# A change to a kernel

A Trainium2 kernel in Tile for eight cores. Each change is traced through the code before it is run; then its result is given, and at the end why.

## The inputs

From the reference program:

~~~python
kernel_name = 'mk_adaln_d1_jaxref_r8_544310'
~~~

The reference program's inputs, by name, type and shape, before any split over the cores:

~~~text
L0_attn_hidden_states: bfloat16 [8, 512, 128]
L0_attn_ln1_g: bfloat16 [128]
L0_attn_ln1_b: bfloat16 [128]
L0_attn_ln2_g: bfloat16 [128]
L0_attn_ln2_b: bfloat16 [128]
L0_attn_q_U: bfloat16 [128, 16, 48]
L0_attn_q_V: bfloat16 [16, 48, 8]
L0_attn_q_b: bfloat16 [16, 8]
L0_attn_k_U: bfloat16 [128, 16, 48]
L0_attn_k_V: bfloat16 [16, 48, 8]
L0_attn_k_b: bfloat16 [16, 8]
L0_attn_v_U: bfloat16 [128, 16, 48]
L0_attn_v_V: bfloat16 [16, 48, 8]
L0_attn_v_b: bfloat16 [16, 8]
L0_attn_out_U: bfloat16 [128, 96]
L0_attn_out_V: bfloat16 [96, 128]
L0_attn_out_b: bfloat16 [128]
L0_attn_fc1_U: bfloat16 [128, 64]
L0_attn_fc1_V: bfloat16 [64, 512]
L0_attn_fc1_b: bfloat16 [512]
L0_attn_fc2_U: bfloat16 [512, 64]
L0_attn_fc2_V: bfloat16 [64, 128]
L0_attn_fc2_b: bfloat16 [128]
L0_ffn_norm_weight: bfloat16 [128]
L0_ffn_router_w: bfloat16 [8, 128]
L0_ffn_sw1: bfloat16 [128, 512]
L0_ffn_sb1: bfloat16 [512]
L0_ffn_sw2: bfloat16 [512, 128]
L0_ffn_sb2: bfloat16 [128]
L0_ffn_ew1: bfloat16 [8, 128, 512]
L0_ffn_eb1: bfloat16 [8, 512]
L0_ffn_ew2: bfloat16 [8, 512, 128]
L0_ffn_eb2: bfloat16 [8, 128]
L0_c: bfloat16 [8, 128]
L0_wmod: bfloat16 [128, 768]
~~~

## The kernel

This version passes the check below.

~~~python
import contextlib
from concourse import mybir, bass
F = mybir.dt.float32
B = mybir.dt.bfloat16
R = mybir.dt.float32r
I32 = mybir.dt.int32
A = mybir.ActivationFunctionType
OP = mybir.AluOpType
AX = mybir.AxisListType
CORES = ("core_a", "core_b", "hbm")
NEG = -1.0e30
P = 128
NT = 4
def input_shard_spec():
    return {
        "L0_attn_hidden_states": (CORES, None, None),
        "L0_c": (CORES, None),
    }
def kernel(tc, ins, outs):
    nc = tc.nc
    g = lambda n: ins["L0_" + n]
    with (
        tc.sbuf_pool(name="per", bufs=1) as per,
        tc.sbuf_pool(name="wk", bufs=2) as wk,
        contextlib.ExitStack() as stack,
    ):
        ps0 = tc.psum_pool(name="ps0", bufs=2)
        ps = ps0.__enter__()
        dma = [nc.sync, nc.scalar, nc.gpsimd]
        def T(shape, dt, name):
            return per.tile(shape, dt, name=name)
        ccol = T([P, 1], B, "ccol")
        nc.scalar.dma_start(out=ccol[:], in_=g("c").rearrange("a p -> p a"))
        wmod = T([P, 768], B, "wmod")
        nc.scalar.dma_start(out=wmod[:], in_=g("wmod")[:, :])
        nc.scalar.preload_act_table_set("natural_log_exp_and_others")
        x_bf = T([P, NT, P], B, "x_bf")
        nc.sync.dma_start(out=x_bf[:], in_=g("attn_hidden_states")[0].rearrange("(n p) d -> p n d", p=P))
        U = {}
        V = {}
        for w in "kqv":
            U[w] = T([P, 768], B, "U" + w)
            V[w] = T([P, 6, 8], B, "V" + w)
        ldU = lambda w, e: e.dma_start(out=U[w][:], in_=g("attn_%s_U" % w).rearrange("d h r -> d (h r)"))
        ldV = lambda w, e: e.dma_start(out=V[w][:], in_=g("attn_%s_V" % w).rearrange("h r e -> (h r) e").rearrange("(p j) e -> p j e", j=6))
        ldU("k", nc.sync)
        ldV("k", nc.sync)
        ldU("q", nc.sync)
        ldV("q", nc.sync)
        prmA = T([4, P], B, "prmA")
        for r0, nm in ((0, "attn_k_b"), (1, "attn_q_b")):
            nc.sync.dma_start(out=prmA[r0:r0 + 1, :], in_=g(nm)[:, :].rearrange("h e -> (h e)").rearrange("(a p) -> a p", p=P))
        nc.sync.dma_start(out=prmA[2:3, :], in_=g("attn_ln1_g").rearrange("(a p) -> a p", p=P))
        nc.sync.dma_start(out=prmA[3:4, :], in_=g("attn_ln1_b").rearrange("(a p) -> a p", p=P))
        ldU("v", nc.sync)
        ldV("v", nc.sync)
        outU = T([P, 96], B, "outU")
        nc.sync.dma_start(out=outU[:], in_=g("attn_out_U")[:, :])
        outV = T([96, P], B, "outV")
        nc.sync.dma_start(out=outV[:], in_=g("attn_out_V")[:, :])
        prm = T([64, P], B, "prm")
        r = 0
        rows = {}
        for nm, n in (("attn_v_b", 1), ("attn_ln2_g", 1), ("attn_ln2_b", 1), ("attn_fc1_b", 4), ("ffn_norm_weight", 1),
                      ("ffn_sb1", 4), ("ffn_eb1", 32), ("ffn_router_w", 8)):
            ap = g(nm)
            src = ap[:, :] if len(ap.shape) == 2 else ap
            if len(ap.shape) == 1:
                src = ap.rearrange("(a p) -> a p", p=P)
            elif nm == "ffn_eb1":
                src = ap.rearrange("e (c p) -> (e c) p", p=P)
            elif nm == "attn_v_b":
                src = ap[:, :].rearrange("h e -> (h e)").rearrange("(a p) -> a p", p=P)
            nc.sync.dma_start(out=prm[r:r + n, :], in_=src)
            rows[nm] = r
            r += n
        nrows = r
        brow = T([1, 2, P], B, "brow")
        nc.sync.dma_start(out=brow[:, 0, :], in_=g("attn_out_b").rearrange("(a p) -> a p", a=1))
        nc.sync.dma_start(out=brow[:, 1, :], in_=g("attn_fc2_b").rearrange("(a p) -> a p", a=1))
        f1U = T([P, 64], B, "f1U")
        nc.sync.dma_start(out=f1U[:], in_=g("attn_fc1_U")[:, :])
        f1V = T([64, 512], B, "f1V")
        nc.sync.dma_start(out=f1V[:], in_=g("attn_fc1_V")[:, :])
        f2U = T([P, 4, 64], B, "f2U")
        nc.sync.dma_start(out=f2U[:], in_=g("attn_fc2_U").rearrange("(c p) r -> p c r", p=P))
        f2V = T([64, P], B, "f2V")
        nc.sync.dma_start(out=f2V[:], in_=g("attn_fc2_V")[:, :])
        eb2 = T([9, P], B, "eb2")
        nc.sync.dma_start(out=eb2[0:8, :], in_=g("ffn_eb2")[:, :])
        nc.sync.dma_start(out=eb2[8:9, :], in_=g("ffn_sb2").rearrange("(a p) -> a p", a=1))
        w1 = T([P, 9, 512], B, "w1")
        w2 = T([P, 9, 4, P], B, "w2")
        onesb = T([P, P], B, "onesb")
        nc.vector.memset(onesb[:], 1.0)
        zer = T([P, 512], B, "zer")
        nc.vector.memset(zer[:], 0.0)
        ident = T([P, P], B, "ident")
        nc.gpsimd.affine_select(out=ident[:], in_=onesb[:], compare_op=OP.is_equal, fill=0.0, base=0,
                                pattern=[[-1, P]], channel_multiplier=1)
        hm0 = T([P, 16], B, "hm0")
        hmask = T([P, 16], B, "hmask")
        nc.gpsimd.affine_select(out=hm0[:], in_=onesb[:, 0:16], compare_op=OP.is_ge, fill=0.0, base=0,
                                pattern=[[-8, 16]], channel_multiplier=1)
        nc.gpsimd.affine_select(out=hmask[:], in_=hm0[:], compare_op=OP.is_ge, fill=0.0, base=7,
                                pattern=[[8, 16]], channel_multiplier=-1)
        mA = T([P, P], B, "mA")
        nc.gpsimd.affine_select(out=mA[:], in_=zer[:, 0:P], compare_op=OP.is_ge, fill=NEG, base=0,
                                pattern=[[-1, P]], channel_multiplier=1)
        epsc = T([P, 1], F, "epsc")
        nc.vector.memset(epsc[:], 1e-5)
        kmask = T([P, 4], F, "kmask")
        nc.vector.tensor_reduce(kmask[:], hmask[:].rearrange("p (j hh) -> p hh j", j=4), axis=AX.X, op=OP.add)
        identR = T([P, P], R, "identR")
        nc.vector.tensor_copy(identR[:], ident[:])
        Va = T([P, NT, 16, 9], B, "Va")
        comb = T([P, NT, 8], F, "comb")
        cbb = T([P, NT, 9], B, "cbb")
        nhalf = T([P, 4], F, "nhalf")
        st = {}
        def act_rsqrt(out, var, n, tag):
            lv = wk.tile([P, n], F, name="lv" + tag)
            nc.scalar.activation(lv[:], var, A.Ln, bias=epsc[:])
            st["exp"] = nc.scalar.activation(out, lv[:], A.Exp, scale=-0.5)
        def pool_rsqrt(out, var, eps, n, tag):
            v = wk.tile([P, n], F, name="prs" + tag)
            nc.gpsimd.tensor_scalar(v[:], var, eps, None, op0=OP.add)
            return nc.gpsimd.tensor_tensor(out, v[:], nhalf[:, 0:n], op=OP.pow)
        ca = wk.tile([P, 1], F, name="ca")
        nc.vector.scalar_tensor_tensor(ca[:], ccol[:], -1.0, ccol[:], op0=OP.mult, op1=OP.max)
        ce = wk.tile([P, 1], F, name="ce")
        nc.scalar.activation(ce[:], ca[:], A.Exp, scale=-1.0)
        cn = wk.tile([P, 1], F, name="cn")
        nc.vector.scalar_tensor_tensor(cn[:], ccol[:], 0.0, ce[:], op0=OP.is_ge, op1=OP.max)
        cd = wk.tile([P, 1], F, name="cd")
        nc.vector.tensor_scalar(cd[:], ce[:], 1.0, None, op0=OP.add)
        nc.vector.tensor_mul(cn[:], cn[:], ccol[:])
        nc.vector.reciprocal(cd[:], cd[:])
        nc.vector.tensor_mul(cn[:], cn[:], cd[:])
        csil = T([P, P], B, "csil")
        nc.vector.tensor_scalar(csil[:], onesb[:], cn[:], None, op0=OP.mult)
        mod = T([P, 6, P], F, "mod")
        warm_ps = ps.tile([P, 512], F, name="dmy", bufs=1)
        def warm(n):
            for _ in range(n):
                nc.tensor.matmul(warm_ps[:], lhsT=onesb[:], rhs=zer[:], start=True, stop=True)
        pe_pro = tc.manual_schedule(engines={mybir.EngineType.PE})
        pe_pro.__enter__()
        warm(5)
        ups = {}
        def fold_t(w):
            ups[w] = ps.tile([P, 768], B, name="ex")
            for j in range(6):
                nc.tensor.transpose(ups[w][:, j * P:(j + 1) * P], U[w][:].rearrange("d (p j) -> d j p", j=6)[:, j, :], ident[:])
        fold_t("k")
        mps = ps.tile([P, 512], F, name="acc")
        nc.tensor.matmul(mps[:, 0:256], lhsT=csil[:], rhs=wmod[:, 0:256], start=True, stop=True)
        fold_t("q")
        warm(3)
        scA = T([P, P], F, "scA")
        nc.vector.tensor_scalar(scA[:], mps[:, P:2 * P], 1.0, None, op0=OP.add)
        nc.scalar.copy(mod[:, 0, :], mps[:, 0:P])
        def stats(src_of, n, tag):
            st = wk.tile([P, n, 6], F, name="st" + tag)
            mv = wk.tile([P, n, 2], F, name="mv" + tag)
            for i in range(n):
                nc.vector.bn_stats(st[:, i, :], src_of(i))
            for i in range(n):
                nc.vector.bn_aggr(mv[:, i, :], st[:, i, :])
            return mv
        bc = lambda t, n=NT: t.unsqueeze(1).to_broadcast([P, n, P])
        mv = stats(lambda i: x_bf[:, i, :], NT, "x")
        rs = wk.tile([P, NT], F, name="rsx")
        act_rsqrt(rs[:], mv[:, :, 1], NT, "x")
        h = T([P, NT, P], F, "h")
        xn = T([P, NT, P], F, "xn")
        n1 = T([P, NT, P], R, "n1")
        for i in range(NT):
            nc.vector.scalar_tensor_tensor(xn[:, i, :], x_bf[:, i, :], mv[:, i, 0:1], scA[:], op0=OP.subtract, op1=OP.mult)
        for i in range(NT):
            nc.vector.scalar_tensor_tensor(h[:, i, :], xn[:, i, :], rs[:, i:i + 1], mod[:, 0, :], op0=OP.mult, op1=OP.add)
        mv = stats(lambda i: h[:, i, :], NT, "h")
        rs = wk.tile([P, NT], F, name="rsh")
        act_rsqrt(rs[:], mv[:, :, 1], NT, "h")
        nmr = wk.tile([P, NT], F, name="nmrh")
        nc.vector.scalar_tensor_tensor(nmr[:], mv[:, :, 0], -1.0, rs[:], op0=OP.mult, op1=OP.mult)
        for i in range(NT):
            if i % 2:
                nc.scalar.activation(n1[:, i, :], h[:, i, :], A.Identity, bias=nmr[:, i:i + 1], scale=rs[:, i:i + 1])
            else:
                nc.vector.tensor_scalar(n1[:, i, :], h[:, i, :], mv[:, i, 0:1], rs[:, i:i + 1], op0=OP.subtract, op1=OP.mult)
        ISQ = 1.0 / (8.0 ** 0.5)
        Wfv = T([P, P], R, "Wfv")
        vbd = {}
        Wf = {}
        for w in "kqv":
            vbd[w] = T([P, 6, 16, 8], B, "vbd" + w)
            nc.gpsimd.tensor_tensor(vbd[w][:], V[w][:].unsqueeze(2).to_broadcast([P, 6, 16, 8]),
                                    hmask[:].unsqueeze(1).unsqueeze(3).to_broadcast([P, 6, 16, 8]), op=OP.mult)
        nc.gpsimd.memset(Va[:, :, :, 8:9], 1.0)
        nc.gpsimd.memset(cbb[:], 1.0)
        nc.gpsimd.memset(nhalf[:], -0.5)
        def fold(w):
            vb = vbd[w]
            ut = T([P, 768], B, "ut" + w)
            nc.scalar.copy(ut[:], ups[w][:])
            wps = ps.tile([P, 512], F, name="mx")
            for j in range(6):
                nc.tensor.matmul(wps[:, 0:P], lhsT=ut[:, j * P:(j + 1) * P], rhs=vb[:, j, :, :].rearrange("p h e -> p (h e)"),
                                 start=(j == 0), stop=(j == 5))
            Wf[w] = Wfv if w == "v" else T([P, P], R, "Wf" + w)
            nc.scalar.activation(Wf[w][:], wps[:, 0:P], A.Copy, scale=ISQ if w == "q" else 1.0)
        fold("k")
        fold("q")
        cpa = ps.tile([P, 512], B, name="pv", bufs=1)
        nc.tensor.transpose(cpa[:, 0:4], prmA[:], ident[0:4, 0:4])
        colA = T([P, 4], F, "colA")
        nc.vector.tensor_copy(colA[:], cpa[:, 0:4])
        qbs = T([P, 1], F, "qbs")
        nc.vector.tensor_scalar(qbs[:], colA[:, 1:2], ISQ, None, op0=OP.mult)
        kbm = T([P, 4], F, "kbm")
        nc.vector.tensor_scalar(kbm[:], kmask[:], colA[:, 0:1], None, op0=OP.mult)
        warm(6)
        fold_t("v")
        x1T = T([P, 512], R, "x1T")
        xps = [ps.tile([P, 512], F, name="acc") for _ in range(2)]
        for i in (2, 3, 0, 1):
            nc.tensor.matmul(xps[i // 2][:, (i % 2) * P:(i % 2 + 1) * P], lhsT=n1[:, i, :], rhs=identR[:], start=True, stop=True)
        nc.vector.tensor_scalar(x1T[:, 256:512], xps[1][:, 0:256], colA[:, 2:3], colA[:, 3:4], op0=OP.mult, op1=OP.add)
        nc.scalar.activation(x1T[:, 0:256], xps[0][:, 0:256], A.Identity, bias=colA[:, 3:4], scale=colA[:, 2:3])
        warm(2)
        fold("v")
        warm(1)
        pe_pro.__exit__(None, None, None)
        ps0.__exit__(None, None, None)
        psA = stack.enter_context(tc.psum_pool(name="psA", bufs=1, reuse_waits="tile"))
        psB_cm = tc.psum_pool(name="psB", bufs=1, reuse_waits="tile")
        psB = psB_cm.__enter__()
        def ext(dt=F, w=512):
            return psA.tile([P, w], dt, name="oth", bufs=1)
        def sct():
            return psB.tile([P, 2, 512], F, name="sc", bufs=3)
        QT = T([P, 512], R, "QT")
        KT = T([P, 4, 512], R, "KT")
        kps = sct()
        nc.tensor.matmul(kps[:, 0, :], lhsT=Wf["k"][:], rhs=x1T[:], start=True, stop=True)
        qps = sct()
        nc.tensor.matmul(qps[:, 0, :], lhsT=Wf["q"][:], rhs=x1T[:], start=True, stop=True)
        nc.scalar.activation(KT[:, 0, :], kps[:, 0, :], A.Identity, bias=kbm[:, 0:1], scale=kmask[:, 0:1])
        nc.vector.tensor_scalar(QT[:, 256:512], qps[:, 0, 256:512], qbs[:], None, op0=OP.add)
        KF = T([P, 512], F, "KF")
        nc.vector.tensor_scalar(KF[:], kps[:, 0, :], colA[:, 0:1], None, op0=OP.add)
        for hh in range(1, 4):
            nc.gpsimd.tensor_scalar(KT[:, hh, :], KF[:], kmask[:, hh:hh + 1], None, op0=OP.mult)
        nc.gpsimd.dma_start(out=w1[:, 8, :], in_=g("ffn_sw1")[:, :])
        nc.gpsimd.dma_start(out=w2[:, 8, :, :], in_=g("ffn_sw2").rearrange("(c p) o -> p c o", p=P))
        for e2 in range(4):
            nc.gpsimd.dma_start(out=w1[:, 2 * e2:2 * e2 + 2, :], in_=g("ffn_ew1")[2 * e2:2 * e2 + 2].rearrange("e d h -> d e h"))
            nc.gpsimd.dma_start(out=w2[:, 2 * e2:2 * e2 + 2, :, :], in_=g("ffn_ew2")[2 * e2:2 * e2 + 2].rearrange("e (c p) o -> p e c o", p=P))
        nc.vector.tensor_scalar(QT[:, 0:256], qps[:, 0, 0:256], qbs[:], None, op0=OP.add)
        def make_v():
            vps = ext()
            for i in range(NT):
                nc.tensor.matmul(vps[:, i * P:(i + 1) * P], lhsT=x1T[:, i * P:(i + 1) * P], rhs=Wfv[:], start=True, stop=True)
            nc.vector.tensor_copy(Va[:, :, :, 0:8], vps[:].rearrange("p (n h e) -> p n h e", n=NT, h=16))
        col = T([P, 64], F, "col")
        rw = T([P, 8], B, "rw")
        C = lambda nm, k=0: col[:, rows[nm] + k:rows[nm] + k + 1]
        def columns():
            cps = ext(B, 1024)
            nc.tensor.transpose(cps[:, 0:nrows], prm[0:nrows, :], ident[0:nrows, 0:nrows])
            nc.vector.tensor_copy(col[:, 0:nrows], cps[:, 0:nrows])
            nc.gpsimd.tensor_copy(rw[:], col[:, rows["ffn_router_w"]:rows["ffn_router_w"] + 8])
            vbb = st["vbb"] = T([P, P], B, "vbb")
            nc.gpsimd.tensor_scalar(vbb[:], onesb[:], C("attn_v_b"), 1.0, op0=OP.mult, op1=OP.mult)
        ouT = T([96, P], B, "ouT")
        fT = T([64, 5, P], B, "fT")
        Wo = T([P, P], B, "Wo")
        F1 = T([P, 512], B, "F1")
        F2 = T([P, 4, P], B, "F2")
        brows = T([P, 2, P], F, "brows")
        hb = T([P, NT, P], F, "hb")
        def ffold1():
            tps = ext(B, 1024)
            nc.tensor.transpose(tps[0:96, 0:P], outU[:], ident[:])
            nc.tensor.transpose(tps[0:64, P:2 * P], f1U[:], ident[:])
            for cki in range(4):
                nc.tensor.transpose(tps[0:64, (2 + cki) * P:(3 + cki) * P], f2U[:, cki, :], ident[:])
            nc.vector.tensor_copy(ouT[:], tps[0:96, 0:P])
            nc.vector.tensor_copy(fT[:], tps[0:64, P:6 * P].rearrange("p (a b) -> p a b", b=P))
        def ffold2():
            wps = ext()
            nc.tensor.matmul(wps[:, 0:P], lhsT=ouT[:], rhs=outV[:], start=True, stop=True)
            nc.vector.tensor_copy(Wo[:], wps[:, 0:P])
        def ffold3():
            wps = ext()
            nc.tensor.matmul(wps[:], lhsT=fT[:, 0, :], rhs=f1V[:], start=True, stop=True)
            nc.vector.tensor_copy(F1[:], wps[:])
        def ffold4():
            wps = ext()
            for cki in range(4):
                nc.tensor.matmul(wps[:, cki * P:(cki + 1) * P], lhsT=fT[:, 1 + cki, :], rhs=f2V[:], start=True, stop=True)
            nc.vector.tensor_mul(F2[:], wps[:].rearrange("p (a b) -> p a b", b=P), bc(gate["a"][:]))
        scB = T([P, P], F, "scB")
        xg = T([P, NT, P], F, "xg")
        def scale_w2():
            for e in (8, 0, 1, 2, 3, 4, 5, 6, 7):
                nc.gpsimd.tensor_mul(w2[:, e, :, :], w2[:, e, :, :], bc(gate["b"][:]))
                if e == 8:
                    nc.gpsimd.tensor_mul(eb2[:], eb2[:], gate["b"][0:9, :])
        gate = {}
        def mod_rest():
            mp2 = ext()
            nc.tensor.matmul(mp2[:], lhsT=csil[:], rhs=wmod[:, 256:768], start=True, stop=True)
            nc.vector.tensor_copy(mod[:, 2:6, :], mp2[:].rearrange("p (a b) -> p a b", b=P))
            for nm, i in (("a", 2), ("b", 5)):
                s = T([P, P], F, "gs" + nm)
                nc.gpsimd.tensor_scalar(s[:], mod[:, i, :], 0.0, 2.0, op0=OP.is_ge, op1=OP.mult)
                nc.gpsimd.tensor_scalar(s[:], s[:], -1.0, 1.0, op0=OP.add, op1=OP.mult)
                gt = T([P, P], F, "gate" + nm)
                nc.gpsimd.tensor_mul(gt[:], s[:], mod[:, i, :])
                nc.gpsimd.tensor_scalar(gt[:], gt[:], 0.25, 1.0, op0=OP.max, op1=OP.mult)
                nc.gpsimd.tensor_mul(gt[:], gt[:], s[:])
                gate[nm] = gt
            nc.gpsimd.tensor_scalar(scB[:], mod[:, 4, :], 1.0, 1.0, op0=OP.add, op1=OP.mult)
        def ffold5():
            bps = ext()
            nc.tensor.matmul(bps[:, 0:P], lhsT=st["vbb"][:], rhs=Wo[:], start=True, stop=False, skip_group_check=True)
            nc.tensor.matmul(bps[:, 0:P], lhsT=onesb[0:1, :], rhs=brow[:, 0, :], start=False, stop=True, skip_group_check=True)
            nc.tensor.matmul(bps[:, P:2 * P], lhsT=onesb[0:1, :], rhs=brow[:, 1, :], start=True, stop=True, skip_group_check=True)
            nc.vector.tensor_copy(brows[:], bps[:, 0:2 * P].rearrange("p (a b) -> p a b", b=P))
            nc.gpsimd.tensor_add(hb[:], h[:], bc(brows[:, 0, :]))
            t = T([P, P], F, "gfb")
            nc.gpsimd.tensor_mul(t[:], gate["a"][:], brows[:, 1, :])
            nc.gpsimd.tensor_add(xg[:], x_bf[:], bc(t[:]))
        rj = lambda j: slice(32 * j, 32 * j + 32)
        units = [(3, jp, (hh,)) for hh in range(4) for jp in range(2)]
        units += [(2, jp, (hh,)) for hh in range(4) for jp in range(2)]
        units += [(1, jp, (2 * x, 2 * x + 1)) for x in range(2) for jp in range(2)]
        units += [(0, jp, (0, 1, 2, 3)) for jp in range(2)]
        pTs = {}
        pvt = {}
        def pvtile():
            st["pv"] = psA.tile([P, 512], F, name="pv", bufs=1)
            return st["pv"][:, 0:288].rearrange("p (a h e) -> p a h e", a=2, e=9)
        def warm2(n):
            if 0 in pvt:
                for _ in range(n):
                    nc.tensor.matmul(st["pv"][:, 288:512], lhsT=onesb[:], rhs=zer[:, 0:224], start=True, stop=True, skip_group_check=True)
        def front(u):
            s, jp, hhs = units[u]
            W = (s + 1) * P
            n = len(hhs)
            sc = sct()
            for k, hh in enumerate(hhs):
                for b in range(2):
                    j = 2 * jp + b
                    nc.tensor.matmul(sc[:, b, k * W:(k + 1) * W], lhsT=QT[rj(j), s * P:(s + 1) * P], rhs=KT[rj(j), hh, 0:W],
                                     start=(k == 0), stop=False, skip_group_check=True)
            for k in range(n):
                for b in range(2):
                    nc.tensor.matmul(sc[:, b, (k + 1) * W - P:(k + 1) * W], lhsT=ident[:], rhs=mA[:], start=False, stop=True, skip_group_check=True)
            small = n > 2
            nm = wk.tile([P, 2, n], B if small else F, name="nm%d" % n, bufs=4)
            nc.vector.tensor_reduce(nm[:], sc[:, :, 0:n * W].rearrange("p b (k w) -> p b k w", w=W), axis=AX.X, op=OP.max, negate=True)
            def finish():
                ex = wk.tile([P, 2, n, W], B, name="ex%d" % (n * W), bufs=4)
                if small:
                    for b in range(2):
                        nc.tensor.matmul(sc[:, b, :].rearrange("p (k w) -> p k w", w=W), lhsT=ident[:],
                                         rhs=nm[:, b, :].unsqueeze(2).to_broadcast([P, n, W]), start=False, stop=True, skip_group_check=True)
                    st["exp"] = nc.scalar.activation(ex[:].rearrange("p b n w -> p b (n w)"), sc[:], A.Exp)
                else:
                    for b in range(2):
                        for k in range(n):
                            st["exp"] = nc.scalar.activation(ex[:, b, k, :], sc[:, b, k * W:(k + 1) * W], A.Exp, bias=nm[:, b, k:k + 1])
                pT = wk.tile([P, 2, n, s + 1, P], B, name="pT%d" % (n * W), bufs=6)
                nc.sync.dma_start_transpose(out=pT[:].rearrange("p b n k q -> p (b n k) q"), in_=ex[:].rearrange("p b n w -> p (b n w)"))
                pTs[u] = pT
            return finish
        def back(u):
            s, jp, hhs = units[u]
            G = 0 if s >= 2 else 1
            if G not in pvt:
                pvt[G] = pvtile()
            pT = pTs.pop(u)
            for b in range(2):
                for k, hh in enumerate(hhs):
                    hd = 4 * (2 * jp + b) + hh
                    for kt in range(s + 1):
                        nc.tensor.matmul(pvt[G][:, s % 2, hd, :], lhsT=pT[:, b, k, kt, :], rhs=Va[:, kt, hd, :],
                                         start=(kt == 0), stop=(kt == s), skip_group_check=True)
        def normalise(G):
            ctx = T([P, 2, 16, 8], B, "ctx%d" % G)
            rd = wk.tile([P, 2, 16], F, name="rd")
            nc.vector.reciprocal(rd[:], pvt[G][:, :, :, 8])
            nc.vector.tensor_mul(ctx[:], pvt[G][:, :, :, 0:8], rd[:].unsqueeze(3).to_broadcast([P, 2, 16, 8]))
            return ctx
        G1, G2 = (2, 2), (0, 2)
        fillers = [None, make_v, None, mod_rest, None, columns, None, ffold1, None, ffold2, None, ffold3, None, ffold4, None, ffold5, scale_w2]
        xm = T([P, NT, P], F, "xm")
        x2T = T([P, 512], B, "x2T")
        nT = T([P, 512], B, "nT")
        cbT = T([9, 512], B, "cbT")
        nosync = mybir.DependencyInfo(mybir.DependencyClass.NoSync, mybir.DependencyReason.DATA)
        def mid(G, ctx, oth):
            t0, n = G
            N = n * P
            sl = slice(t0 * P, t0 * P + N)
            tg = slice(t0, t0 + n)
            v2 = lambda t: t.rearrange("p (a b) -> p a b", b=P)
            cp = oth(B, 1024)
            for o in range(n):
                nc.tensor.transpose(cp[:, o * P:(o + 1) * P], ctx[:, o, :, :].rearrange("p h e -> p (h e)"), ident[:])
            cT = wk.tile([P, N], B, name="cT")
            nc.vector.tensor_copy(cT[:], cp[:, 0:N])
            yield
            ap = oth()
            for o in range(n):
                nc.tensor.matmul(ap[:, o * P:(o + 1) * P], lhsT=cT[:, o * P:(o + 1) * P], rhs=Wo[:], start=True, stop=True)
            h2 = wk.tile([P, n, P], F, name="h2")
            nc.vector.tensor_add(h2[:], v2(ap[:, 0:N]), hb[:, tg, :])
            mv2 = stats(lambda o: h2[:, o, :], n, "m")
            rs2 = wk.tile([P, n], F, name="rs2")
            if t0 == 2:
                act_rsqrt(rs2[:], mv2[:, :, 1], n, "m")
                po = None
            else:
                po = pool_rsqrt(rs2[:], mv2[:, :, 1], 1e-5, n, "a")
            xh = wk.tile([P, n, P], F, name="xh")
            xi = nc.gpsimd.tensor_mul(xh[:], h2[:], bc(gate["a"][:], n))
            if po:
                tc.add_manual_dep(xi.ins, po.ins.name, nosync, reason="the root first")
            nc.gpsimd.tensor_add(xh[:], xh[:], xg[:, tg, :])
            yield
            n2 = wk.tile([P, n, P], B, name="n2")
            for o in range(n):
                nc.vector.tensor_scalar(n2[:, o, :], h2[:, o, :], mv2[:, o, 0:1], rs2[:, o:o + 1], op0=OP.subtract, op1=OP.mult)
            tp = oth(B, 1024)
            for o in range(n):
                nc.tensor.transpose(tp[:, o * P:(o + 1) * P], n2[:, o, :], ident[:])
            nc.vector.tensor_scalar(x2T[:, sl], tp[:, 0:N], C("attn_ln2_g"), C("attn_ln2_b"), op0=OP.mult, op1=OP.add)
            yield
            gl = wk.tile([P, 4, N], B, name="gl")
            for c2 in range(2):
                hp = psC.tile([P, 512], F, name="ha", bufs=2)
                for c in (2 * c2, 2 * c2 + 1):
                    o = (c % 2) * N
                    nc.tensor.matmul(hp[:, o:o + N], lhsT=F1[:, c * P:(c + 1) * P], rhs=x2T[:, sl], start=True, stop=True)
                for c in (2 * c2, 2 * c2 + 1):
                    o = (c % 2) * N
                    gi = nc.scalar.activation(gl[:, c, :], hp[:, o:o + N], A.Gelu_apprx_tanh, bias=C("attn_fc1_b", c))
                    tc.add_manual_dep(gi.ins, st["exp"].ins.name, nosync, reason="one table load")
            yield
            mp = oth()
            for c in range(4):
                for o in range(n):
                    nc.tensor.matmul(mp[:, o * P:(o + 1) * P], lhsT=gl[:, c, o * P:(o + 1) * P], rhs=F2[:, c, :], start=(c == 0 and o == 0), stop=(c == 3),
                                     skip_group_check=True)
            nc.vector.tensor_add(xm[:, tg, :], v2(mp[:, 0:N]), xh[:])
            mv3 = stats(lambda o: xm[:, t0 + o, :], n, "m")
            rs3 = wk.tile([P, n], F, name="rs3")
            pool_rsqrt(rs3[:], mv3[:, :, 1], 1e-5, n, "b")
            h3 = wk.tile([P, n, P], F, name="h3")
            for o in range(n):
                nc.vector.scalar_tensor_tensor(h3[:, o, :], xm[:, t0 + o, :], mv3[:, o, 0:1], scB[:], op0=OP.subtract, op1=OP.mult)
            yield
            for o in range(n):
                nc.vector.scalar_tensor_tensor(h3[:, o, :], h3[:, o, :], rs3[:, o:o + 1], mod[:, 3, :], op0=OP.mult, op1=OP.add)
            sq = wk.tile([P, P], F, name="sq")
            ms = wk.tile([P, n], F, name="ms")
            for o in range(n):
                nc.vector.tensor_tensor_reduce(sq[:], h3[:, o, :], h3[:, o, :], 1.0 / 128.0, 1e-8, OP.mult, OP.add, ms[:, o:o + 1])
            rr = wk.tile([P, n], F, name="rr")
            nc.gpsimd.tensor_tensor(rr[:], ms[:], nhalf[:, 0:n], op=OP.pow)
            yield
            nn = wk.tile([P, n, P], B, name="nn")
            for o in range(n):
                nc.vector.tensor_scalar(nn[:, o, :], h3[:, o, :], rr[:, o:o + 1], None, op0=OP.mult)
            tp = oth(B, 1024)
            for o in range(n):
                nc.tensor.transpose(tp[:, o * P:(o + 1) * P], nn[:, o, :], ident[:])
            nc.vector.tensor_scalar(nT[:, sl], tp[:, 0:N], C("ffn_norm_weight"), None, op0=OP.mult)
            yield
            lp = oth()
            for o in range(n):
                nc.tensor.matmul(lp[:, o * 8:o * 8 + 8], lhsT=nT[:, (t0 + o) * P:(t0 + o + 1) * P], rhs=rw[:], start=True, stop=True)
            pr = wk.tile([P, n, 8], F, name="pr")
            nc.scalar.activation(pr[:], lp[:, 0:n * 8].rearrange("p (a b) -> p a b", b=8), A.Tanh, scale=0.5)
            nc.vector.tensor_scalar(pr[:], pr[:], 0.5, 0.5, op0=OP.mult, op1=OP.add)
            m8 = wk.tile([P, n, 8], F, name="m8")
            pm = wk.tile([P, n, 8], F, name="pm")
            for o in range(n):
                nc.vector.max(m8[:, o, :], pr[:, o, :])
                nc.vector.scalar_tensor_tensor(pm[:, o, :], pr[:, o, :], m8[:, o, 1:2], pr[:, o, :], op0=OP.is_ge, op1=OP.mult)
            dn = wk.tile([P, n], F, name="dn")
            nc.vector.tensor_reduce(dn[:], pm[:], axis=AX.X, op=OP.add)
            nc.vector.tensor_scalar(dn[:], dn[:], 1e-6, None, op0=OP.add)
            nc.vector.reciprocal(dn[:], dn[:])
            nc.vector.tensor_mul(cbb[:, tg, 0:8], pm[:], dn[:].unsqueeze(2).to_broadcast([P, n, 8]))
            nc.vector.tensor_mul(comb[:, tg, :], pm[:], dn[:].unsqueeze(2).to_broadcast([P, n, 8]))
            yield
            tp = oth(B, 1024)
            for o in range(n):
                nc.tensor.transpose(tp[0:9, o * P:(o + 1) * P], cbb[:, t0 + o, :], ident[:])
            nc.vector.tensor_copy(cbT[:, sl], tp[0:9, 0:N])
            yield
        acc = T([P, NT, P], F, "moeacc")
        mine = T([P, NT, P], B, "mine")
        seen = set()
        def hidden(e, t0, n):
            N = n * P
            hs = wk.tile([P, 4, 512], B, name="hs", bufs=3)
            bias = lambda c: C("ffn_sb1", c) if e == 8 else C("ffn_eb1", e * 4 + c)
            per_bank = 512 // N
            def step(c0):
                if n == 4:
                    act = c0 != 1
                else:
                    act = c0 == 0 or e % 2 == 0
                hp = psC.tile([P, 512], F, name="ha" if act else "hd", bufs=2 if act else 1)
                for c in range(c0, c0 + per_bank):
                    o = (c - c0) * N
                    nc.tensor.matmul(hp[:, o:o + N], lhsT=w1[:, e, c * P:(c + 1) * P], rhs=nT[:, t0 * P:t0 * P + N], start=True, stop=True)
                for c in range(c0, c0 + per_bank):
                    o = (c - c0) * N
                    if act:
                        nc.scalar.activation(hs[:, c, 0:N], hp[:, o:o + N], A.Relu, bias=bias(c))
                    else:
                        nc.vector.tensor_scalar(hs[:, c, 0:N], hp[:, o:o + N], bias(c), 0.0, op0=OP.add, op1=OP.max)
            return hs, [lambda c0=c0: step(c0) for c0 in range(0, 4, per_bank)]
        def output(e, t0, n, hs, last=()):
            box = []
            def step(o):
                if not box:
                    box.append(psC.tile([P, 512], F, name="acc", bufs=3))
                op_ = box[0][:, o * P:(o + 1) * P]
                t = t0 + o
                for c in range(4):
                    nc.tensor.matmul(op_, lhsT=hs[:, c, o * P:(o + 1) * P], rhs=w2[:, e, c, :], start=(c == 0), stop=(c == 3 and e != 8))
                if e == 8:
                    nc.tensor.matmul(op_, lhsT=cbT[:, t * P:(t + 1) * P], rhs=eb2[:], start=False, stop=True)
                if o < n - 1:
                    return
                if e == 8:
                    sl = slice(t0, t0 + n)
                    nc.vector.tensor_add(acc[:, sl, :], box[0][:, 0:n * P].rearrange("p (a b) -> p a b", b=P), (acc if t0 in seen else xm)[:, sl, :])
                else:
                    for k in range(n):
                        t = t0 + k
                        nc.vector.scalar_tensor_tensor((mine if t in last else acc)[:, t, :], box[0][:, k * P:(k + 1) * P], comb[:, t, e:e + 1],
                                                       (acc if t in seen else xm)[:, t, :], op0=OP.mult, op1=OP.add)
                seen.update(range(t0, t0 + n))
            return [lambda o=o: step(o) for o in range(n)]
        def weave(a, b):
            steps = [((i + 0.5) / len(a), 0, f) for i, f in enumerate(a)] + [((i + 0.5) / len(b), 1, f) for i, f in enumerate(b)]
            for _, _, f in sorted(steps, key=lambda x: x[:2]):
                f()
        def warm3(n):
            if n:
                w = psC.tile([P, 512], F, name="hd", bufs=1)
                for _ in range(n):
                    nc.tensor.matmul(w[:], lhsT=onesb[:], rhs=zer[:], start=True, stop=True)
        with tc.manual_schedule(engines={mybir.EngineType.PE}):
            pend = {}
            backs = list(range(16))
            hook = {}
            for u in range(len(units) + 1):
                if u < len(units):
                    pend[u] = front(u)
                if u - 1 in pend:
                    pend.pop(u - 1)()
                want = u - 5 if u < 17 else {17: 14, 18: 16}.get(u, 16)
                while backs and backs[0] < want:
                    back(backs.pop(0))
                if u == 18:
                    ctx1 = normalise(0)
                    m1 = mid(G1, ctx1, ext)
                if u in (19, 20):
                    next(m1)
                f = fillers.pop(0) if fillers else None
                if f:
                    f()
        with tc.manual_schedule(engines={mybir.EngineType.PE, mybir.EngineType.DVE}):
            next(m1)
            psB_cm.__exit__(None, None, None)
            psC = stack.enter_context(tc.psum_pool(name="psC", bufs=2, reuse_waits="tile"))
            next(m1)
            for u in range(16, len(units) - 1):
                back(u)
            next(m1)
            back(len(units) - 1)
            ctx2 = normalise(1)
            m2 = mid(G2, ctx2, lambda dt=F, w=512: psA.tile([P, w], dt, name="pv", bufs=1))
            warm3(0)
            next(m1)
            next(m2)
            next(m1)
            next(m2)
            h0, s0 = hidden(0, 2, 2)
            weave(s0, [])
            next(m1)
            next(m2)
            next(m2)
            jobs = [(1, 2, 2), (2, 2, 2), (3, 2, 2), (8, 2, 2)] + [(e, 0, 4) for e in range(4, 8)] + [(e, 0, 2) for e in (8, 0, 1, 2, 3)]
            extra = {(2, 2, 2): [m2], (3, 2, 2): [m1, m2], (8, 2, 2): [m2], (4, 0, 4): [m2], (6, 0, 4): [m2]}
            cur = (0, 2, 2), h0
            for i, j in enumerate(jobs + [None]):
                for m in extra.get(j, ()):
                    next(m)
                hn, sn = hidden(*j) if j else (None, [])
                (e, t0, n), hc = cur
                last = (2, 3) if e == 7 else (0, 1) if j is None else ()
                weave(sn, output(e, t0, n, hc, last))
                cur = j, hn
        for G in (G1, G2):
            every = T([P, 8, 2 * P], B, "every%d" % G[0])
            with tc.collective(replica_groups=[list(range(8))], shared_outs=[every[:]], sems=1) as cc:
                (recv,) = cc.sems
                cc.remote_dma_broadcast_einops(every[:], mine[:, G[0]:G[0] + 2, :].rearrange("p n d -> p (n d)"), remote_sem=recv, repeat="R p f -> S p R f")
                cc.wait_inc(recv, 16, acquire=[every[:]])
            for o in range(2):
                s0 = (G[0] + o) * P
                (nc.sync, nc.scalar)[o].dma_start(out=outs[0][:, s0:s0 + P, :].rearrange("r p d -> p r d"), in_=every[:, :, o * P:(o + 1) * P])
~~~

## The check

Each version is built for the chip and then run in the instruction-level simulator with its race detector on. The run must end, and the outputs must be finite and agree with the reference within bounds. A version can fail by a data race, a semaphore race, a deadlock, NaN or inf, wrong values, a read of memory that it has not written, or a refusal by the build. The simulator fills memory that was never written with NaN and refuses most reads of bytes that still belong to an earlier tile. Tile gives a tile its slot at its first write; tiles of one tag take their slots in the order in which the code first writes them, while other ready work may be reordered; a deadlock over slots is found when the kernel is built.

## Change 1, to the kernel above

~~~diff
--- before.py
+++ after.py
@@ -487,11 +487,13 @@
                 nc.tensor.matmul(lp[:, o * 8:o * 8 + 8], lhsT=nT[:, (t0 + o) * P:(t0 + o + 1) * P], rhs=rw[:], start=True, stop=True)
             pr = wk.tile([P, n, 8], F, name="pr")
             nc.scalar.activation(pr[:], lp[:, 0:n * 8].rearrange("p (a b) -> p a b", b=8), A.Tanh, scale=0.5)
+            yield
             nc.vector.tensor_scalar(pr[:], pr[:], 0.5, 0.5, op0=OP.mult, op1=OP.add)
             m8 = wk.tile([P, n, 8], F, name="m8")
             pm = wk.tile([P, n, 8], F, name="pm")
             for o in range(n):
                 nc.vector.max(m8[:, o, :], pr[:, o, :])
+            for o in range(n):
                 nc.vector.scalar_tensor_tensor(pm[:, o, :], pr[:, o, :], m8[:, o, 1:2], pr[:, o, :], op0=OP.is_ge, op1=OP.mult)
             dn = wk.tile([P, n], F, name="dn")
             nc.vector.tensor_reduce(dn[:], pm[:], axis=AX.X, op=OP.add)
@@ -508,6 +510,7 @@
         acc = T([P, NT, P], F, "moeacc")
         mine = T([P, NT, P], B, "mine")
         seen = set()
+        split = ((3, 2), (8, 2), (8, 0), (1, 0), (3, 0))
         def hidden(e, t0, n):
             N = n * P
             hs = wk.tile([P, 4, 512], B, name="hs", bufs=3)
@@ -517,7 +520,7 @@
                 if n == 4:
                     act = c0 != 1
                 else:
-                    act = c0 == 0 or e % 2 == 0
+                    act = c0 == 0 or (e, t0) not in split
                 hp = psC.tile([P, 512], F, name="ha" if act else "hd", bufs=2 if act else 1)
                 for c in range(c0, c0 + per_bank):
                     o = (c - c0) * N
@@ -529,6 +532,7 @@
                     else:
                         nc.vector.tensor_scalar(hs[:, c, 0:N], hp[:, o:o + N], bias(c), 0.0, op0=OP.add, op1=OP.max)
             return hs, [lambda c0=c0: step(c0) for c0 in range(0, 4, per_bank)]
+        todo = []
         def output(e, t0, n, hs, last=()):
             box = []
             def step(o):
@@ -540,8 +544,9 @@
                     nc.tensor.matmul(op_, lhsT=hs[:, c, o * P:(o + 1) * P], rhs=w2[:, e, c, :], start=(c == 0), stop=(c == 3 and e != 8))
                 if e == 8:
                     nc.tensor.matmul(op_, lhsT=cbT[:, t * P:(t + 1) * P], rhs=eb2[:], start=False, stop=True)
-                if o < n - 1:
-                    return
+                if o == n - 1:
+                    todo.append(combine)
+            def combine():
                 if e == 8:
                     sl = slice(t0, t0 + n)
                     nc.vector.tensor_add(acc[:, sl, :], box[0][:, 0:n * P].rearrange("p (a b) -> p a b", b=P), (acc if t0 in seen else xm)[:, sl, :])
@@ -595,24 +600,26 @@
             warm3(0)
             next(m1)
             next(m2)
+            warm3(0)
             next(m1)
-            next(m2)
+            warm3(0)
             h0, s0 = hidden(0, 2, 2)
             weave(s0, [])
+            next(m2)
             next(m1)
-            next(m2)
-            next(m2)
             jobs = [(1, 2, 2), (2, 2, 2), (3, 2, 2), (8, 2, 2)] + [(e, 0, 4) for e in range(4, 8)] + [(e, 0, 2) for e in (8, 0, 1, 2, 3)]
-            extra = {(2, 2, 2): [m2], (3, 2, 2): [m1, m2], (8, 2, 2): [m2], (4, 0, 4): [m2], (6, 0, 4): [m2]}
+            extra = {(1, 2, 2): [m2, m1], (2, 2, 2): [m2], (3, 2, 2): [m2, m1], (8, 2, 2): [m2, m2, m2], (4, 0, 4): [m2], (5, 0, 4): [m2]}
             cur = (0, 2, 2), h0
             for i, j in enumerate(jobs + [None]):
-                for m in extra.get(j, ()):
-                    next(m)
                 hn, sn = hidden(*j) if j else (None, [])
                 (e, t0, n), hc = cur
                 last = (2, 3) if e == 7 else (0, 1) if j is None else ()
                 weave(sn, output(e, t0, n, hc, last))
                 cur = j, hn
+                for m in extra.get(j, ()):
+                    next(m)
+                while todo:
+                    todo.pop(0)()
         for G in (G1, G2):
             every = T([P, 8, 2 * P], B, "every%d" % G[0])
             with tc.collective(replica_groups=[list(range(8))], shared_outs=[every[:]], sems=1) as cc:
~~~

### Trace

1. Hunks in order.
 - `mid`, router stage: a `yield` after the `A.Tanh` activation into `pr`, and the loop over `m8`/`pm` cut in two. This touches `pr`, `m8`, `pm`, and `lp` on tag "oth" or "pv".
 - `split`: five (e, t0) pairs.
 - `hidden`: `act` for n=2 now comes from `split`, which picks tag "ha" (2 slots) or "hd" (1 slot) and ScalarE or VectorE.
 - `todo = []`; in `output`, the reads of the "acc" PSUM tile become `combine`, queued by the last step.
 - Tail: `next` calls reordered, `warm3(0)` added twice, `extra` rewritten and run after `weave`, then `todo` drained.

2. Does every generator stage still run exactly once? The new `mid` has ten stages: 1 `cT`, 2 `h2`/`xh`, 3 `x2T`, 4 `gl`, 5 `xm`, 6 `rr`, 7 `nT`, 8a `lp`/tanh, 8b `comb`/`cbb`, 9 `cbT`.
 m1: `if u in (19, 20)` gives 1 and 2. Then `next(m1)` before psC gives 3, after psC 4, after the backs 5, after `warm3(0)` 6, then 7, and after `weave(s0, [])` 8a. In the loop, j=(1,2,2) gives 8b and j=(3,2,2) gives 9. That is ten.
 m2: 1 before the loop, 2 after `weave(s0, [])`, then 3 at (1,2,2), 4 at (2,2,2), 5 at (3,2,2), 6, 7 and 8a at (8,2,2), 8b at (4,0,4), 9 at (5,0,4). That is also ten. The tenth `next` stops at the final `yield`, so no StopIteration arises.

3. Is `nT` written before `hidden` reads it? `hidden(0, 2, 2)` reads columns 256:512, and m1 stage 7 comes two calls earlier. Experts 1, 2, 3 and 8 with t0=2 read the same half. `hidden(4, 0, 4)` reads 0:512 in the iteration after j=(8,2,2), whose `extra` entry `[m2, m2, m2]` includes stage 7, writing 0:256. Both halves exist before the first wide read.

4. First trip, j=(1,2,2): `hidden(1,2,2)` and `output(0,2,2)` are woven. The step with o=1 appends `combine`. Then m2 stage 3 and m1 stage 8b run; 8b writes `comb[:, 2:4, :]`. Then `todo.pop(0)()` runs expert 0's `combine`, which reads `comb[:, 2, 0:1]` and `comb[:, 3, 0:1]`. Had `combine` stayed inside the step, it would have preceded 8b; `while todo:` after the `next(m)` loop settles that.

5. Middle trips. At j=(4,0,4) `output(8,2,2)` multiplies `lhsT=cbT[:, t * P:(t + 1) * P]` for t=2,3; m1 stage 9 ran at the end of j=(3,2,2). At the end of j=(4,0,4), 8b of m2 writes `comb` for tiles 0 and 1. At j=(5,0,4) `output(4,0,4)` runs, then m2 stage 9, then `combine` for expert 4, which reads `comb` for tiles 0..3. All four rows are present. `output(8,0,2)` runs at j=(1,0,2), well after `cbT` 0:256 was written.

6. Does delaying `combine` upset `seen` or the closures? `combine` closes over the parameters `e, t0, n, last` and the list `box` of its own `output` call, so the later rebinding of `(e, t0, n), hc = cur` does not reach it. Expert 0 finds `seen` empty and reads `xm` tiles 2,3, from m1 stage 5. Expert 4 finds {2,3}, so tiles 0,1 come from `xm`, written by m2 stage 5 at j=(3,2,2), and tiles 2,3 from `acc`. Expert 8 with t0=2 and with t0=0 both find their tile in `seen`. The queue drains each trip, so `seen` is current.

7. Last trip, j=None: `sn` is empty, `output(3,0,2)` runs with last=(0,1), `extra.get(None, ())` is empty, and `combine` writes `mine` tiles 0,1. Expert 7's `combine`, with last=(2,3), wrote tiles 2,3 and put 0,1 in `acc`. All four tiles of `mine` are written before the broadcast.

8. Slots of PSUM. psA holds "oth" and "pv", two banks; psC holds ha 2, hd 1, acc 3: eight in all, unchanged. Each "acc" tile's readers are emitted before the next `output` allocates, so three slots suffice although PE and DVE keep program order. "hd" is now first written by `hidden(3,2,2)` at c0=2; its VectorE reader is in the same step, ahead of any later "hd" write. For m1 `lp` takes "oth", and its only reader is the tanh before the new `yield`, so stage 9's `tp` can take the slot. For m2 the same holds on "pv", and `pvt[1]` ended with `normalise(1)`.

9. Can a PE/DVE cycle arise at j=(8,2,2), where three m2 stages stand together? DVE: stage 6 `h3` and `ms`, then stage 7 `nn`, the `nT` evacuation, then expert 3's `combine`. PE: stage 7 transposes wait on `nn`, which waits on the Pool's `rr`, which waits on `ms`; then `lp` waits on `nT`. PE waits for nothing from that `combine` before it. Every edge points backward in program order.

10. SBUF tags with two slots across the new interleaving. "mvm" is written in order m1 mv2, m1 mv3, m2 mv2, m2 mv3; m2 mv2 reuses the slot last read in m1 stage 3, long past. "xh", "h3" and "pr" have one tile per generator, so both fit. "hs" has three slots and at most two live tiles. "gl" of m1 is read in stage 5, before m2 stage 4 writes its own.

11. Engine legality. ACT handles Relu with a `[P,1]` bias from PSUM, as it already did for other experts; VectorE's form has one PSUM tensor input plus a scalar pointer. The split loops write all `m8` rows before `m8[:, o, 1:2]` is read as a scalar. The Trainium skill's VectorE page warns that such a same-engine read of a statistic needs a semaphore; `m8` is an ordinary pool tile, so Tile's read-after-write tracking places it. `warm3(0)` falls through `if n:` and allocates nothing.

12. Do matmul flags change in a shared bank? `output` still issues tile o's full group before tile o+1's `start=True`, in one 2 KiB bank. The Trainium skill's PSUM page states that such a start clears bits, not data; the finished group's values stay, and the later `combine` reads them intact.

13. Weighing: no fault was found. The riskiest access is expert 0's delayed read of `comb[:, t, e:e + 1]`, since 8b now runs after expert 0's matmuls; `while todo:` placed after `next(m)`, with m1 in `extra[(1, 2, 2)]`, closes it. The forecast is that the version passes.

Verdict before the run: it passes the check (chance of passing: 94 in 100).

### Result

The version passed the check.

## Why change 1 passed

A near version read memory that it had not written, or went out of bounds:

~~~text
concourse.bass_interp.WorkerFailure: Worker process crashed during simulation: 1 (exit code 1), 2 (exit code 1), 3 (exit code 1), 4 (exit code 1), 5 (exit code 1), 6 (exit code 1), 7 (exit code 1), 8 (exit code 1)
Worker 1 raised RuntimeError: Attempt to read data for sbuf tensor comb_177 (id: 37) accessed memory that's uninitialized
(The other workers' errors are in this exception's `raised`, and on stderr.)
~~~

From that version to this one:

~~~diff
--- before.py
+++ after.py
@@ -533,4 +533,5 @@
                         nc.vector.tensor_scalar(hs[:, c, 0:N], hp[:, o:o + N], bias(c), 0.0, op0=OP.add, op1=OP.max)
             return hs, [lambda c0=c0: step(c0) for c0 in range(0, 4, per_bank)]
+        todo = []
         def output(e, t0, n, hs, last=()):
             box = []
@@ -544,6 +545,7 @@
                 if e == 8:
                     nc.tensor.matmul(op_, lhsT=cbT[:, t * P:(t + 1) * P], rhs=eb2[:], start=False, stop=True)
-                if o < n - 1:
-                    return
+                if o == n - 1:
+                    todo.append(combine)
+            def combine():
                 if e == 8:
                     sl = slice(t0, t0 + n)
@@ -617,4 +619,6 @@
                 for m in extra.get(j, ()):
                     next(m)
+                while todo:
+                    todo.pop(0)()
         for G in (G1, G2):
             every = T([P, 8, 2 * P], B, "every%d" % G[0])
~~~

The place most easily broken is expert 0's read of `comb`. The new `yield` leaves `nc.vector.tensor_mul(comb[:, tg, :], ...)` in the stage after the Tanh. For m1 that stage is its ninth `next`, which `extra = {(1, 2, 2): [m2, m1], ...}` now runs after `weave` in the first trip. That same `weave` issues `output(0, 2, 2)`, whose scaling reads `comb[:, t, e:e + 1]` for t = 2 and 3.

The near version did that scaling inside the last output step, so the first read of `comb` came before any write of it. Its message names `comb_177` as uninitialized; the printed order leaves only expert 0's read: every later scaling is issued after the stage that writes its rows, and no earlier line reads `comb`.

Here the step only does `todo.append(combine)`, and `while todo:` drains after the `next(m)` loop, so rows 2 and 3 are written first. Rows 0 and 1 are written by m2 at j=(4,0,4), before expert 4 reads them at j=(5,0,4). The kernel before change 1 was protected by the `next(m1)` after `weave(s0, [])`, which wrote `comb` before the loop.

The deciding rule: Tile tracks dependencies in the order in which the code issues accesses, so a read issued before the first write waits for no write, and the simulator stopped it as a read of uninitialized memory.

The trace in hindsight. Step 4 decided it: it placed stage 8b between expert 0's matmuls and its `combine`, and foresaw that an inline read "would have preceded 8b", which is the near version's failure. Recounted, the ten stages of each generator and the eight PSUM banks agree with the code. Step 5 is false in one trip: `output(8,0,2)` runs at j=(0,0,2), since (0, 0, 2) follows (8, 0, 2) in `jobs`, not at j=(1,0,2); that is still after m2 stage 9 wrote `cbT` 0:256 at j=(5,0,4), so its conclusion holds. Step 11 is false in "Relu with a `[P,1]` bias from PSUM": the bias is `C(...)`, a slice of `col` in the SBUF pool `per`; only the input `hp` is in PSUM. The result settles the doubts over slots and the PE/DVE cycle for the build and simulator; the chip was not run. No step rested on a left-out line.

To carry over. When a generator stage is split or its `next` calls are moved past the code that consumes its output, count the stages trip by trip and check that the stage writing each buffer is issued before the first read of it, here `comb` before expert 0's scaling.
